# A change to a kernel

A Trainium2 kernel in raw Bass. Each change is traced through the code before it is run; then its result is given, and at the end why.

## The inputs

From the reference program:

~~~python
kernel_name = 'mk_seq_postln_d1_jaxref_r4_e78b05'
~~~

The reference program's inputs, by name, type and shape:

~~~text
L0_attn_x: float32 [2, 4096, 256]
L0_attn_w_q: float32 [256, 256]
L0_attn_w_k: float32 [256, 256]
L0_attn_w_v: float32 [256, 256]
L0_attn_g_q: float32 [16]
L0_attn_g_k: float32 [16]
L0_attn_w_o: float32 [256, 256]
L0_attn_b_o: float32 [256]
L0_attn_gamma: float32 [256]
L0_attn_beta: float32 [256]
L0_ffn_w_gate: float32 [704, 256]
L0_ffn_w_up: float32 [704, 256]
L0_ffn_w_down: float32 [256, 704]
~~~

## The kernel

This version passes the check below. Parts that the changes do not touch are left out, as marked.

~~~python
from contextlib import ExitStack
import numpy as np
import concourse.bass as bass
from concourse import mybir
F32 = mybir.dt.float32
FP16 = mybir.dt.float16
I32 = mybir.dt.int32
ALU = mybir.AluOpType
ACT = mybir.ActivationFunctionType
AX_X = mybir.AxisListType.X
P = 128
B, T, D = 2, 4096, 256
H, HD = 16, 16
F = 704
DC = D // P
BLK = 512
TB = BLK // P
NBLK = B * T // BLK
QB = T // BLK
KT = T // P
HG = 4
NG = H // HG
NS = TB * 2 * H
NUNIT = B * NG * QB
# ... lines 25 to 27 left out
NW = 2 * FT_FULL + 1
# ... lines 29 to 31 left out
EXPONENT = 0x7F800000
ROUNDER = 1.5 * 2.0 ** 22
TIE_DOWN = 1.0 - 2.0 ** -22
PAIRS = [(0, 0), (0, 1), (1, 0), (1, 1)]
HROWS = HD * len(PAIRS)
QK_UP = 2.0 ** 12
NPART = 2
NR = 2 * NPART
GROUPS = [4, 2] * 20 + [2, 2, 2, 2]
BANK = (0, 4)
C_BANK = 6
SUM_BANK = 7
NGRP = len(GROUPS)
FIRST = [sum(GROUPS[:g]) for g in range(NGRP)]
# ... lines 46 to 61 stand in the diff
PREP = {3 + 4 * i: i for i in range(9)}
LAST_SIG, LAST_HI = 3, 4
W_FIRST = 7
LAST = {9: 0, 11: 1, 13: "gates", 15: 2, 17: 3}
NTAIL = HG
LOOP_FROM = 2
BODY = 7
PT_BANKS = (7, 0, 1, 2)
# ... lines 70 to 78 stand in the diff
    def start(self, base):
        self.base, self.n = base, 0
# ... lines 81 to 86 left out
    def after(self, ins):
        self.need(self.mark(ins))
def bcast(ap, n):
    return ap.unsqueeze(len(ap.shape)).to_broadcast(list(ap.shape) + [n])
def build(nc, x, w_q, w_k, w_v, g_q, g_k, w_o, b_o, gamma, beta, w_gate, w_up, w_down, out):
    qd = nc.dram_tensor("q_parts", [B, NPART, D, T], FP16).ap()
# ... lines 93 to 99 stand in the diff
    with ExitStack() as ctx:
        def sb(name, shape, dt=F32):
            return ctx.enter_context(nc.sbuf_tensor(name, shape, dt))
        def sem(name):
            return ctx.enter_context(nc.semaphore(name))
        ps = ctx.enter_context(nc.psum_tensor("ps", [P, 8, 512], F32))
        idf = sb("idf", [P, P])
# ... lines 107 to 109 left out
        wo = sb("wo", [P, DC, D])
        wdot = sb("wdot", [P, DC, 2 * H])
        wtmp = sb("wtmp", [P, 2 * D])
        gqk = sb("gqk", [P, 2, HD])
# ... lines 114 to 116 left out
        wgu = sb("wgu", [P, NW, D])
        wdn = sb("wdn", [P, DC, F])
# ... lines 119 to 124 left out
        s_wdot = sem("s_wdot")
# ... lines 126 to 129 left out
        def carve(base, at, shape, dt=F32):
            words = int(np.prod(shape)) // (4 // mybir.dt.size(dt))
            ap = base[:, at:at + words]
            if dt != F32:
                ap = ap.bitcast(dt)
            names = "abc"[:len(shape)]
            if len(shape) > 1:
                ap = ap.rearrange(f"p ({' '.join(names)}) -> p {' '.join(names)}", **dict(zip(names, shape)))
            return ap
# ... lines 139 to 141 left out
        part = [carve(room, 6144 + 1024 * m, [TB, 2 * D], FP16) for m in range(NPART)]
# ... lines 143 to 146 left out
        xnT = sb("xnT", [P, DC, BLK])
        xT = sb("xT", [P, DC, BLK])
        last_pt = [carve((xT, xnT)[r // 2][:, :, :].rearrange("p c n -> p (c n)"), r % 2 * BLK, [2, BLK], FP16)
                   for r in range(NR)]
        vz = sb("vz", [P, 2, TB, D + 2 * H])
# ... lines 152 to 160 left out
        a_ev = sem("a_ev")
# ... lines 162 to 176 left out
        a_outv = sem("a_outv")
        a_last = sem("a_last")
# ... lines 179 to 185 stand in the diff
        b_in = [sem(f"b_in{i}") for i in range(2)]
        b_sc = sem("b_sc")
        b_act = sem("b_act")
        b_pv = sem("b_pv")
        b_ev = sem("b_ev")
        b_gq = sem("b_gq")
# ... lines 192 to 197 stand in the diff
        m_xn = sb("m_xn", [P, D])
        m_e = sb("m_e", [P, D])
# ... lines 200 to 202 left out
        m_xqT = sb("m_xqT", [P, DC, P])
# ... lines 204 to 214 left out
        l_f = sem("l_f")
# ... lines 216 to 229 left out
        l_out = sem("l_out")
        l_st = [sem(f"l_st{i}") for i in range(2)]
# ... lines 232 to 237 stand in the diff
        sg = carve(room, 4864, [F])
        hb = carve(room2, 0, [2, F])
        hq = carve(room2, 2 * F, [F])
        hqT = carve(room2, 3 * F, [FT_FULL + 1, P])
        x_xn = carve(room2, 3 * F + 768, [D])
        x_e = carve(room2, 3 * F + 1024, [D])
# ... lines 244 to 254 left out
        c_f = [sem(f"c_f{i}") for i in range(2)]
# ... lines 256 to 286 left out
        def wait(eng, s, v):
            if not isinstance(v, int) or v > 0:
                eng.wait_ge(s, v)
# ... lines 290 to 300 left out
        def units(fori, unit, before=lambda r: None):
# ... lines 302 to 309 left out
        def begins(j, g):
            return not isinstance(j, int) or j >= 1
        def ends(j, g):
            return not isinstance(j, int) or HG * j + g > HG
# ... lines 314 to 319 left out
        def _(sp):
# ... lines 321 to 323 left out
            sp.dma_start(xin[:, 0].rearrange("p (t d) -> p t d", t=TB), x_blk[0]).then_inc(a_x[0], 16)
# ... lines 325 to 331 left out
            for m, g in enumerate((g_q, g_k)):
                sp.dma_start(gqk[:, m, :], g.rearrange("(a d) -> a d", a=1).to_broadcast([P, HD])).then_inc(s_w, 16)
            sp.dma_start(wo[:, :, :], rows(w_o)).then_inc(s_w, 16)
            sp.dma_start(bo[:, :], b_o.rearrange("(a d) -> a d", a=1).to_broadcast([P, D])).then_inc(s_w, 16)
            sp.dma_start(xin[:, 1].rearrange("p (t d) -> p t d", t=TB), x_blk[1]).then_inc(a_x[1], 16)
            for i, w in enumerate((w_gate, w_up)):
                sp.dma_start(wgu[:, i * FT_FULL:(i + 1) * FT_FULL, :], rows(w[0:nf, :])).then_inc(s_ffn, 16)
                sp.dma_start(wgu[i * FR:(i + 1) * FR, NW - 1, :], w[nf:F, :]).then_inc(s_ffn, 16)
            sp.dma_start(wdn[:, :, :], rows(w_down)).then_inc(s_ffn, 16)
            def a_step(k, par):
# ... lines 342 to 347 left out
                if has(k + 2, 0, NBLK):
                    wait(sp, a_tr, 2 * (k + 1))
                    sp.dma_start(xin[:, par].rearrange("p (t d) -> p t d", t=TB), x_blk[k + 2]).then_inc(a_x[par], 16)
                def parts(r):
# ... lines 352 to 355 left out
                    dst = (qd, kd)[r % 2][m // QB, r // 2, :, bass.ds((m % QB) * BLK, BLK)]
                    sp.dma_start(dst.rearrange("(c r) t -> r c t", r=P), pt[:, 2 * r:2 * r + 2, :])\
                      .then_inc(a_out[r], 16)
                if has(m, 0, NBLK):
                    parts(0)
                    wait(sp, a_gT, m + 1)
                    sp.dma_start(gqd[m // QB, :, bass.ds((m % QB) * BLK, BLK)], gT[:, :]).then_inc(a_outg, 16)
                    parts(1)
                    parts(2)
                if has(n, 0, NBLK):
                    wait(sp, a_vg, n + 1)
                    for g in range(NG):
                        sp.dma_start(vd[n // QB, g, :, bass.ds((n % QB) * TB, TB), :],
                                     vz[:, 1 - par, :, g * HG * HD:(g + 1) * HG * HD]).then_inc(a_outv, 16)
                if has(m, 0, NBLK):
                    parts(3)
            def load_unit(j, g, par):
                b, i = j // QB, j % QB
                if isinstance(j, int) and j == 1 and g == 0:
                    for r in range(NR):
                        sp.wait_ge(a_out[r], 16 * NBLK)
                    sp.wait_ge(a_outv, 16 * NG * NBLK)
                    sp.wait_ge(a_outg, 16 * NBLK)
                for m, (pk, pq) in enumerate(PAIRS):
                    for hh in range(2):
                        o = hh * HROWS + m * HD
                        rows = slice(g * HG * HD, (g + 1) * HG * HD)
                        sp.dma_start(ks[o:o + HD, par],
                                     kd[b, pk, rows, :].rearrange("(w e d) t -> e d w t", w=2, e=2)[hh])\
                          .then_inc(b_in[par], 16)
# ... lines 386 to 392 stand in the diff
                m = NBLK - 1
                for r in range(NR):
                    sp.wait_ge(a_lastev, r + (2 if r > 1 else 1))
                    if r == 2:
                        sp.dma_start(gqd[m // QB, :, (m % QB) * BLK:(m % QB + 1) * BLK], gT[:, :]).then_inc(a_outg, 16)
                    dst = (qd, kd)[r % 2][m // QB, r // 2, :, (m % QB) * BLK:(m % QB + 1) * BLK]
                    sp.dma_start(dst.rearrange("(c r) t -> r c t", r=P), last_pt[r]).then_inc(a_out[r], 16)
# ... lines 400 to 410 stand in the diff
                sp.dma_start(out_tile[k], m_xo[:, par]).then_inc(l_st[par], 16)
            def unit(j, g):
                u, par = HG * j + g, g % 2
                b, i = j // QB, j % QB
                sp.wait_ge(b_ev, u + 1)
                sp.sem_inc(sp_pass, 1)
# ... lines 417 to 419 left out
                for h in range(HG):
                    sp.dma_start(gqb[32 * h:32 * h + 32, :],
                                 gqd[b, g * HG + h:g * HG + h + 1, bass.ds(i * BLK, BLK)]
                                 .to_broadcast([32, BLK])).then_inc(b_gq, 16)
                if begins(j, g):
                    k = u - HG
# ... lines 426 to 434 stand in the diff
                    load_unit(j, g + 1, 1 - par)
                else:
                    load_unit((j + 1) % (NUNIT // HG), 0, 1 - par)
# ... lines 438 to 451 stand in the diff
                sp.dma_start(out_tile[NT - NTAIL + k], xo[:, k % 2]).then_inc(c_st[k % 2], 16)
            for q in range(2):
# ... lines 454 to 456 left out
        def _(pool):
            pool.memset(idf[:, :], 0.0).then_inc(s_id0, 1)
            pool.wait_ge(s_id0, 1)
            pool.affine_select(out=idf[:, :], in_=idf[:, :], compare_op=ALU.not_equal, fill=1.0, base=0,
# ... lines 461 to 467 stand in the diff
                    return
                v = vz[:, par, :, 0:D].rearrange("p t (h d) -> p t h d", d=HD)
                wait(pool, a_gate, n + 1)
                pool.tensor_tensor(v, v, bcast(gate[:, :, H:2 * H], HD), ALU.mult).then_inc(a_vg, 1)
                wait(pool, a_hi, n + 1)
                wait(pool, a_pt, NR * n)
                pool.tensor_tensor(part[1], qk[par][:, :, :], part[0], ALU.subtract).then_inc(a_lo, 1)
            a_steps(pool.Fori, a_step)
            def unit(j, g):
                if begins(j, g):
# ... lines 478 to 483 stand in the diff
            def c_step(s, q4):
                kx, kh = s + 1, s - 1
                if has(kx, 0, NTAIL):
                    wait(pool, c_xinv, kx + 1)
                    wait(pool, c_xt, kx)
                    pool.tensor_tensor(blocks(x_xn), blocks(x1[:, kx % RING]),
# ... lines 490 to 501 left out
                if has(k, 0, NTAIL):
                    wait(pool, c_xl[q], 16 * (k // 4 + 1))
                    pool.tensor_tensor(xr[:, q], xr[:, q], bo[:, :], ALU.add).then_inc(c_xb, 1)
# ... lines 505 to 511 left out
        def _(act):
# ... lines 513 to 515 left out
            def high_part(n, par):
# ... lines 517 to 519 left out
                act.copy(part[0], qk[par][:, :, :]).then_inc(a_hi, 1)
            def a_step(k, par):
                n, m = k - 1, k - 2
                def parts(r):
# ... lines 524 to 527 left out
                def tile(t):
                    if has(k, 0, NBLK):
                        wait(act, a_qkv, TB * k + t + 1)
# ... lines 531 to 537 left out
                        act.copy(vz[:, par, t], ps[:, 6, 0:D + 2 * H]).then_inc(a_ev, 1)
                if has(k, 0, NBLK):
                    wait(act, a_tr, 2 * (k + 1))
                    wait(act, a_qkv, TB * k)
                    act.copy(xT[:, :, :], ps[:, 2:4, :]).then_inc(a_xT, 1)
# ... lines 543 to 557 left out
            def unit(j, g):
                u = HG * j + g
                for n in range(NGRP):
                    if isinstance(u, int) and u == 0:
                        if n == 4:
                            act.wait_ge(a_ss, NBLK)
                        if n == 6:
                            for r in range(NR):
                                act.wait_ge(a_out[r], 16 * (NBLK - 1))
                    c, m, o = (NGRP // 2 * g + n // 2) % RES_CYCS, GROUPS[n], BANK[n % 2]
                    act.wait_ge(b_sc, u * NGRP + n + 1)
                    act.activation(res[:, c, o:o + m, :], ps[:, o:o + m, :], ACT.Sigmoid,
                                   scale=2 * SHARP / QK_UP ** 2, bias=-2 * SHARP * THRESH).then_inc(b_act, 1)
# ... lines 571 to 585 left out
            def c_step(s, q4):
# ... lines 587 to 608 left out
                wait(act, c_ln, sum(1 for r in range(-3, s + 1) if has(r + 2, 0, NTAIL) or has(r - 3, 0, NTAIL)))
# ... lines 610 to 619 left out
        def _(dve):
            chain = Chain(dve, dve_step)
            mark, need, after = chain.mark, chain.need, chain.after
# ... lines 623 to 629 left out
            def quantize(dst, src, w):
# ... lines 631 to 643 left out
                return dve.tensor_tensor(dst.rearrange("p (n e) -> p n e", e=16), t3, bcast(scale, 16), ALU.mult)
            dve.wait_ge(s_w, 16 * WEIGHT_LOADS)
            for c in range(DC):
                after(dve.tensor_tensor(wtmp.rearrange("p (m h d) -> p m h d", m=2, d=HD),
                                        wqk[:, c, :].rearrange("p (m h d) -> p m h d", m=2, d=HD),
                                        gqk[:, :, :].unsqueeze(2).to_broadcast([P, 2, H, HD]), ALU.mult))
# ... lines 650 to 655 stand in the diff
                if K:
                    wait(dve, a_x[par], 16 * (k // 2 + 1))
                    for t in range(TB):
                        ins = dve.bn_stats(st[:, t, :], xin[:, par, t * D:(t + 1) * D])
                    d = mark(ins)
                if N:
# ... lines 662 to 667 stand in the diff
                    for t in range(TB):
                        ins = dve.bn_aggr(mv[:, t, :], st[:, t, :])
# ... lines 670 to 674 left out
                if K:
                    need(d)
                    e = mark(dve.tensor_scalar(sm[:, 0, NS:], mv[:, :, 1], LN_EPS, None, ALU.add))
# ... lines 678 to 683 stand in the diff
                                            sm[:, 1, NS + t:NS + t + 1], ALU.subtract, ALU.mult)
                ins.then_inc(a_xh, 1)
            def a_step(k, par):
                n, m, other = k - 1, k - 2, 1 - par
                if has(k, 0, NBLK):
                    wait(dve, a_tr, 2 * k + 1)
                    wait(dve, a_qkv, TB * k)
# ... lines 691 to 696 left out
                if has(n, 0, NBLK):
                    y = sm[:, 1, 0:NS]
                    dve.tensor_tensor(sm[:, 4, 0:NS].rearrange("p (t n) -> p t n", t=TB), vz[:, other, :, D:],
                                      y.rearrange("p (t n) -> p t n", t=TB), ALU.mult).then_inc(a_z, 1)
                    q3 = qk[other][:, :, :].rearrange("p t (n d) -> p (t n) d", d=HD)
                    dve.tensor_tensor(q3, q3, bcast(y, HD), ALU.mult).then_inc(a_qn, 1)
                if has(k + 1, 0, NBLK):
                    norm_x(k + 1, other)
                def parts(r):
# ... lines 706 to 710 left out
                if has(n, 0, NBLK):
# ... lines 712 to 714 left out
                    dve.tensor_scalar(gate.rearrange("p t n -> p (t n)"), sm[:, 5, 0:NS], 0.75, 0.25,
                                      ALU.mult, ALU.add).then_inc(a_gate, 1)
# ... lines 717 to 720 left out
            at = chain.n
# ... lines 722 to 730 left out
            def keep_last():
                for i, what in enumerate(LAST.values()):
                    dve.wait_ge(a_last, i + 1)
                    if what == "gates":
                        wait(dve, a_outg, 16 * (NBLK - 1))
# ... lines 736 to 739 left out
            def normalize(dst, src):
                after(dve.bn_stats(m_lst[:, :], src))
                dve.sem_inc(dve_pass, 1)
# ... lines 743 to 747 left out
            def to_grid(dst, src, w, scales, xn, e, t):
# ... lines 749 to 751 left out
                after(dve.tensor_scalar(scale, scale, 1 / 6, QUANT_EPS, ALU.mult, ALU.max))
                after(dve.reciprocal(inv, scale))
                after(dve.tensor_scalar(inv, inv, TIE_DOWN, None, ALU.mult))
                after(dve.tensor_tensor(xn3, src3, bcast(inv, 16), ALU.mult))
                after(dve.tensor_scalar(e.bitcast(I32), xn.bitcast(I32), EXPONENT, None, ALU.bitwise_and))
                after(dve.tensor_scalar(e, e, ROUNDER, ROUNDER, ALU.mult, ALU.max))
# ... lines 758 to 765 stand in the diff
                           .then_inc(l_hT, 1)
                    else:
                        dve.tensor_copy(m_hqT[:, 4, :], ps[:, C_BANK, 0:P])
                        dve.tensor_copy(m_hqT[0:FR, 5, :], ps[0:FR, C_BANK, P:2 * P]).then_inc(l_hT, 1)
            def end_tile(k, par):
                dve.wait_ge(l_D, k + 1)
                wait(dve, l_st[par], 16 * (k // 2))
                after_fin(dve.tensor_tensor(m_xo[:, par], ps[:, C_BANK, 0:D], m_x1[:, par], ALU.add), k)
                normalize(m_xo[:, par], m_xo[:, par]).then_inc(l_out, 1)
# ... lines 775 to 777 left out
            def begin_tile(k, par):
                x1 = m_x1[:, par]
                dve.wait_ge(l_P, k + 1)
                dve.wait_ge(l_xb, k + 1)
# ... lines 782 to 793 stand in the diff
                        dve.tensor_tensor(m_tg[:, cols], ps[:, C_BANK, 0:FH], m_sg[:, cols], ALU.mult)\
                           .then_inc(l_ge, 1)
                    else:
                        dve.wait_ge(l_G, 4 * k + p + 1)
# ... lines 798 to 811 stand in the diff
                    ins = dve.tensor_copy(wdnT[:, 2 * i:2 * i + 2, :].rearrange("p j n -> p (j n)"), ps[:, C_BANK, :])
                elif i == 2:
                    dve.tensor_copy(wdnT[:, 4, :], ps[:, C_BANK, 0:D])
                    ins = dve.tensor_copy(wdnT[0:FR, 5, :], ps[0:FR, C_BANK, D:2 * D])
                else:
# ... lines 817 to 819 left out
                    else:
                        for m in range(2):
                            dve.tensor_copy(wguT[:, c, m * F + 512:m * F + 640], ps[:, C_BANK, m * P:(m + 1) * P])
                        for m in range(2):
                            ins = dve.tensor_copy(wguT[:, c, m * F + 640:(m + 1) * F],
                                                  ps[:, C_BANK, 2 * P + m * FR:2 * P + (m + 1) * FR])
# ... lines 826 to 839 stand in the diff
                        dve.wait_ge(s_ffn, 16 * FFN_LOADS)
                    if g < 2:
                        for n in (range(0, W_FIRST), range(W_FIRST, DC + NW))[g]:
                            rows, w = (wdn[:, n, :], F) if n < DC else (wgu[:, n - DC, :], D)
# ... lines 844 to 849 left out
            at = [0]
# ... lines 851 to 860 left out
            def c_step(s, q4):
                kx, kl, kh, kf = s + 1, s + 2, s - 1, s - 3
                X, L, HH, FI, S = (has(k, 0, NTAIL) for k in (kx, kl, kh, kf, s))
# ... lines 864 to 867 left out
                if X:
                    wait(dve, c_x1, kx + 1)
                    wait(dve, c_xq, kx - 1)
                    dve.sem_inc(dve_pass, 1)
                    a = mark(dve.tensor_reduce(xsc, x1[:, kx % RING].rearrange("p (n e) -> p n e", e=16),
                                               AX_X, ALU.max, apply_absolute_value=True))
                if L:
                    wait(dve, c_r, kl + 1)
                    dve.sem_inc(dve_pass, 1)
# ... lines 877 to 886 left out
                if HH:
                    wait(dve, c_su, kh + 1)
                    wait(dve, c_hq, kh - 1)
                    dve.sem_inc(dve_pass, 1)
                    b = mark(dve.tensor_reduce(hsc, hk.rearrange("p (n e) -> p n e", e=16),
                                               AX_X, ALU.max, apply_absolute_value=True))
                if FI:
                    wait(dve, c_D, kf + 1)
                    wait(dve, c_st[p2], 16 * (kf // 2))
                    dve.tensor_tensor(xo[:, p2], ps[:, 1, 0:D], x1[:, kf % RING], ALU.add).then_inc(c_fin, 1)
# ... lines 897 to 899 left out
                if FI:
                    wait(dve, c_fin, kf + 1)
                    dve.sem_inc(dve_pass, 1)
# ... lines 903 to 906 left out
                if LN:
                    need(d)
                    dve.sem_inc(dve_pass, 1)
# ... lines 910 to 951 left out
                if X:
                    need(a)
                    dve.scalar_tensor_tensor(out=x_t, in0=x_t, scalar=ROUNDER, in1=x_e,
                                             op0=ALU.subtract, op1=ALU.subtract).then_inc(c_xt, 1)
# ... lines 956 to 963 left out
                if HH:
                    wait(dve, c_hxn, kh + 1)
                    dve.tensor_scalar(q_e[:, :].bitcast(I32), q_xn[:, :].bitcast(I32), EXPONENT, None,
                                      ALU.bitwise_and).then_inc(c_he, 1)
# ... lines 968 to 979 left out
                if HH:
# ... lines 981 to 985 left out
                    dve.scalar_tensor_tensor(out=q_t[:, :], in0=q_t[:, :], scalar=ROUNDER, in1=q_e[:, :],
                                             op0=ALU.subtract, op1=ALU.subtract).then_inc(c_ht, 1)
            tail_steps(c_step)
        @block.tensor
        def _(pe):
            def a_step(k, par):
                m = k - 2
                K, M = has(k, 0, NBLK), has(m, 0, NBLK)
                def parts(r):
# ... lines 995 to 1007 left out
                def gates():
                    if M:
                        wait(pe, a_gate, m + 1)
                        if K:
                            wait(pe, a_xT, k + 1)
                        for t in range(TB):
                            ins = pe.transpose(ps[0:H, GT_BANK, t * P:(t + 1) * P], gate[:, t, 0:H], idf[:, :])
                        ins.then_inc(a_gt, 1)
                def tile(t):
                    if K:
                        tok = slice(t * P, (t + 1) * P)
                        wait(pe, a_ev, TB * k + t - 1)
                        for c in range(DC):
                            pe.matmul(ps[:, 4 + t % 2, :], xnT[:, c, tok], wqk[:, c, :], start=c == 0, stop=c == DC - 1)
                        wait(pe, a_ev, TB * k + t)
# ... lines 1023 to 1062 left out
            pe.wait_ge(s_wdot, DC)
            a_steps(pe.Fori, a_step)
            def scores(n, par):
                for i in range(GROUPS[n]):
                    kt, h = divmod(FIRST[n] + i, HG)
                    o = h % 2 * HROWS
                    ins = pe.matmul(ps[:, BANK[n % 2] + i, :], ks[o:o + HROWS, par, h // 2, kt * P:(kt + 1) * P],
                                    qs[o:o + HROWS, par, h // 2, :], start=True, stop=True)
                ins.then_inc(b_sc, 1)
            def sums(kt, par, g):
                for h in range(HG):
# ... lines 1074 to 1086 stand in the diff
                    ins.then_inc(l_P, 1)
                elif what == "X":
                    pe.wait_ge(l_xq, k + 1)
                    wait(pe, l_fin, k)
                    for c in range(DC):
# ... lines 1092 to 1103 left out
            def end_piece(what, k):
# ... lines 1105 to 1109 left out
                elif what == "H1":
                    pe.wait_ge(l_hT, 2 * k + 1)
                    pe.transpose(c_ps[:, 0:P], m_hq[:, 4 * P:5 * P], idf[:, :])
                    pe.transpose(ps[0:FR, C_BANK, P:2 * P], m_hq[:, 5 * P:F], idf[:, :]).then_inc(l_H, 1)
                else:
                    half = int(what[1])
                    if half == 0:
                        pe.wait_ge(l_hT, 2 * k + 2)
                        pe.wait_ge(l_r, k + 1 if isinstance(k, int) and k == NT - NTAIL - 1 else k + 2)
# ... lines 1119 to 1124 left out
            def turn_weights(i):
                if i == 0:
                    pe.wait_ge(w_q_done, DC + NW)
# ... lines 1128 to 1141 left out
            def turn_last(i, what):
                wait(pe, a_lastev, i)
                if what == "gates":
                    pe.wait_ge(a_gate, NBLK)
                    for t in range(TB):
                        ins = pe.transpose(ps[0:H, C_BANK, t * P:(t + 1) * P], gate[:, t, 0:H], idf[:, :])
                else:
                    pe.wait_ge((a_hi, a_lo)[what // 2], NBLK)
# ... lines 1150 to 1156 left out
            def unit(j, g):
                u, par = HG * j + g, g % 2
                for n in range(NGRP):
                    pe.wait_ge(b_act, u * NGRP + n + 1)
                    if n + 2 < NGRP:
                        scores(n + 2, par)
                    else:
# ... lines 1164 to 1173 stand in the diff
                        begin_piece(BEGIN[n], u - HG)
                    if n in LAST and isinstance(u, int) and u == 0:
# ... lines 1176 to 1185 stand in the diff
            units(pe.Fori, unit)
            for n in END:
                end_piece(END[n], NT - NTAIL - 1)
            flat = ps[:, :, :].rearrange("p b n -> p (b n)")
            pe.wait_ge(b_ev, NUNIT + 1)
            pe.wait_ge(l_fin, NT - NTAIL)
            def c_step(s, q4):
                q2 = q4 % 2
# ... lines 1194 to 1203 left out
                if has(k, 0, NTAIL):
                    wait(pe, c_hq, k + 1)
                    wait(pe, c_hT, k)
                    for j in range(FT_FULL + 1):
                        w = P if j < FT_FULL else FR
                        o = 6 * 512 + j * P
                        ins = pe.transpose(flat[0:w, o:o + P], hq[:, j * P:j * P + w], idf[:, :])
# ... lines 1211 to 1220 stand in the diff
                    wait(pe, c_xq, kx + 1)
                    wait(pe, c_xT, kx)
                    for c in range(DC):
                        ins = pe.transpose(ps[:, 0, D + c * P:D + (c + 1) * P], xq[:, c * P:(c + 1) * P], idf[:, :])
# ... lines 1225 to 1236 left out
def kernel(**inputs):
# ... lines 1238 to 1241 left out
    for name in _INS:
        a = np.ascontiguousarray(inputs[name])
        arrays[f"in_{name}_dram"] = a
        args.append(nc.dram_tensor(f"in_{name}_dram", a.shape, mybir.dt.from_np(a.dtype), kind="ExternalInput").ap())
    args.append(nc.dram_tensor("out_0_dram", (B, T, D), F32, kind="ExternalOutput").ap())
# ... lines 1247 to 1249 left out
~~~

## The check

Each version is built for the chip and then run in the instruction-level simulator with its race detector on. The run must end, and the outputs must be finite and agree with the reference within bounds. A version can fail by a data race, a semaphore race, a deadlock, NaN or inf, wrong values, a read of memory that it has not written, or a refusal by the build. The simulator fills memory that was never written with NaN and refuses most reads of bytes that still belong to an earlier tile.

## Change 1, to the kernel above

~~~diff
--- before.py
+++ after.py
@@ -46,16 +46,30 @@
 CYC = 6
 RES_CYCS = 4
 assert sum(GROUPS) == KT * HG and NGRP % 4 == 0
-NIN = 2 * 2 * len(PAIRS) + 1
+NIN = 2 * 2 * len(PAIRS) + 2
 def sums_at(g):
     at = {0: [], 40: [29], 42: [30], 43: [31]}
     for c in range(10):
         if c:
             at[4 * c] = [3 * c - 1, 3 * c]
-        at[4 * c + 2] = [0, 1] if c == 0 else [3 * c + 1]
+        at[4 * c + 2] = [1, 0] if c == 0 else [3 * c + 1]
     return at.get(g, [])
+def split_at(n):
+    return [SPLIT.index(c) for c in SPLIT if 4 * c + 4 == n]
 assert sorted(k for g in range(NGRP) for k in sums_at(g)) == list(range(KT))
+SPLIT = [0, 1, 2, 4, 5, 6, 7, 8]
+NSPLIT = len(SPLIT)
+RES_UP = 2.0 ** 12
+V_TOP = 2.0 ** 22
+FIRST_KT = 1
+NST = 2 * HG
+def is_split(kt):
+    return kt % 3 == 0 and kt // 3 in SPLIT
 FH = F // 2
+SPLIT_POS = []
+for g in range(NGRP):
+    for i in split_at(g):
+        SPLIT_POS.append(sum(not is_split(k) for n in range(g + 1) for k in sums_at(n)) + len(SPLIT_POS))
 BEGIN = {7: "P", 19: "X", 23: "G0", 27: "G1", 31: "G2", 35: "G3"}
 END = {0: "H0", 3: "H1", 11: "D0", 15: "D1"}
 GATE_ACT = {25: 0, 29: 1}
@@ -70,9 +84,9 @@
 GT_BANK = 3
 WEIGHT_LOADS = 9
 FFN_LOADS = 5
-A_CHAIN = 14
+A_CHAIN = 16
 RING = 8
-L_CHAIN = 45
+L_CHAIN = 45 + NSPLIT
 class Chain:
     def __init__(self, eng, sem):
         self.eng, self.sem, self.base, self.n = eng, sem, 0, 0
@@ -93,7 +107,7 @@
     kd = nc.dram_tensor("k_parts", [B, NPART, D, T], FP16).ap()
     gqd = nc.dram_tensor("q_gates", [B, H, T], F32).ap()
     vd = nc.dram_tensor("v_gated", [B, NG, P, KT, HG * HD], F32).ap()
-    fd = nc.dram_tensor("fused_t", [B, D, T], F32).ap()
+    fd = nc.dram_tensor("fused_t", [B, 2, D, T], F32).ap()
     x_blk = x.rearrange("b (n t p) d -> (b n) p t d", t=TB, p=P)
     x_tile = x.rearrange("b (n p) d -> (b n) p d", p=P)
     out_tile = out.rearrange("b (n p) d -> (b n) p d", p=P)
@@ -179,7 +193,7 @@
         a_lastev = sem("a_lastev")
         ks = carve(room, 0, [2, 2, T], FP16)
         res = carve(room2, 0, [RES_CYCS, CYC, BLK])
-        vt = sb("vt", [P, 2, KT * HG * HD + HD])
+        vt = sb("vt", [P, 2, KT * HG * HD])
         qs = sb("qs", [P, 2, 2, BLK], FP16)
         gqb = sb("gqb", [P, BLK])
         fs = sb("fs", [P, BLK])
@@ -192,6 +206,29 @@
         b_st = sem("b_st")
         w_q_done = sem("w_q_done")
         sp_pass = sem("sp_pass")
+        vmx = wtmp[:, 0:NBLK * TB]
+        vp = carve(wtmp, 64, [2, HG, 2 * HD])
+        ones = wtmp[0:1, 320:448]
+        v_up, v_down, v_mx = (gqk[:, :, :].rearrange("p m d -> p (m d)")[:, i:i + 1] for i in range(3))
+        v_one = gqk[0:1, 1, 0:1]
+        vh = carve(xT[:, :, :].rearrange("p c n -> p (c n)"), 0, [2, NSPLIT, HG * 2 * HD], FP16)
+        wgu_flat = wgu[:, :, :].rearrange("p n d -> p (n d)")
+        wdn_flat = wdn[:, :, :].rearrange("p n d -> p (n d)")
+        xnT_flat = xnT[:, :, :].rearrange("p c n -> p (c n)")
+        r_hi = [carve(wgu_flat, 1024 * i, [HG * BLK], FP16) for i in range(2)]
+        r_lo = [carve(a, 0, [HG * BLK], FP16) for a in (wdn_flat, xnT_flat)]
+        m_f2 = carve(wgu_flat, 2048, [DC, P])
+        b_cv = sem("b_cv")
+        b_v = sem("b_v")
+        v_mxd = sem("v_mxd")
+        v_row = sem("v_row")
+        v_oned = sem("v_oned")
+        v_col = sem("v_col")
+        v_s = sem("v_s")
+        v_pad = sem("v_pad")
+        l_fs = sem("l_fs")
+        v_st = sem("v_st")
+        pool_pass = sem("pool_pass")
         m_x = sb("m_x", [P, D])
         m_f = sb("m_f", [P, DC, P])
         m_x1 = sb("m_x1", [P, 2, D])
@@ -232,6 +269,7 @@
         xr = carve(xT[:, :, :].rearrange("p c n -> p (c n)"), 0, [4, D])
         x1 = carve(room, 1024, [RING, D])
         ft = carve(xnT[:, :, :].rearrange("p c n -> p (c n)"), 0, [2, DC, P])
+        ft2 = carve(wgu_flat, 0, [2, DC, P])
         xq = carve(room, 3584, [D])
         xqT = carve(room, 3840, [2, DC, P])
         xo = carve(room, 4352, [2, D])
@@ -386,7 +424,8 @@
                         sp.dma_start(qs[o:o + HD, par],
                                      qd[b, pq, rows, bass.ds(i * BLK, BLK)]
                                      .rearrange("(w e d) t -> e d w t", w=2, e=2)[hh]).then_inc(b_in[par], 16)
-                sp.dma_start(vt[:, par, 0:KT * HG * HD], vd[b, g].rearrange("p k e -> p (k e)"))\
+                sp.dma_start(vt[:, par], vd[b, g].rearrange("p k e -> p (k e)")).then_inc(b_in[par], 16)
+                sp.dma_start(vp[:, par, :, 0:HD], vd[b, g, :, FIRST_KT, :].rearrange("p (h d) -> p h d", d=HD))\
                   .then_inc(b_in[par], 16)
             a_steps(sp.Fori, a_step)
             def store_last():
@@ -400,11 +439,13 @@
             def store_sums(j, g):
                 b, i = j // QB, j % QB
                 for h in range(HG):
-                    sp.dma_start(fd[b, (g * HG + h) * HD:(g * HG + h + 1) * HD, bass.ds(i * BLK, BLK)],
-                                 fs[32 * h:32 * h + HD, :]).then_inc(b_st, 16)
-            def load_sums(dst, j, t):
+                    for lo in range(2):
+                        o = 32 * h + lo * HD
+                        sp.dma_start(fd[b, lo, (g * HG + h) * HD:(g * HG + h + 1) * HD, bass.ds(i * BLK, BLK)],
+                                     fs[o:o + HD, :]).then_inc(b_st, 16)
+            def load_sums(dst, lo, j, t):
                 b, i = j // QB, j % QB
-                return sp.dma_start(dst, fd[b, :, bass.ds(i * BLK + t * P, P)].rearrange("(c r) t -> r c t", r=P))
+                return sp.dma_start(dst, fd[b, lo, :, bass.ds(i * BLK + t * P, P)].rearrange("(c r) t -> r c t", r=P))
             def store_out(k, par):
                 wait(sp, l_out, k + 1)
                 sp.sem_inc(sp_pass, 1)
@@ -426,9 +467,10 @@
                     wait(sp, l_r, k)
                     sp.sem_inc(sp_pass, 1)
                     sp.dma_start(m_x[:, :], x_tile[k]).then_inc(l_x, 16)
-                    sp.wait_ge(b_st, 16 * HG * u)
+                    sp.wait_ge(b_st, 16 * NST * u)
                     sp.sem_inc(sp_pass, 1)
-                    load_sums(m_f[:, :, :], j - 1, g).then_inc(l_f, 16)
+                    load_sums(m_f[:, :, :], 0, j - 1, g).then_inc(l_f, 16)
+                    load_sums(m_f2, 1, j - 1, g).then_inc(l_f, 16)
                 if first:
                     store_last()
                 if g < HG - 1:
@@ -438,14 +480,16 @@
                 if ends(j, g):
                     store_out(u - HG - 1, (g - 1) % 2)
             units(sp.Fori, unit)
+            sp.wait_ge(b_ev, NUNIT + 1)
+            store_sums(NUNIT // HG - 1, HG - 1)
+            sp.wait_ge(b_v, NUNIT + 1)
             for k in range(NTAIL):
                 sp.dma_start(xr[:, k], x_tile[NT - NTAIL + k]).then_inc(c_xl[k], 16)
-            sp.wait_ge(b_ev, NUNIT + 1)
-            store_sums(NUNIT // HG - 1, HG - 1)
-            sp.wait_ge(b_st, 16 * HG * NUNIT)
+            sp.wait_ge(b_st, 16 * NST * NUNIT)
             for k in range(NTAIL):
                 wait(sp, c_P, k - 1)
-                load_sums(ft[:, k % 2], NUNIT // HG - 1, k).then_inc(c_f[k % 2], 16)
+                load_sums(ft[:, k % 2], 0, NUNIT // HG - 1, k).then_inc(c_f[k % 2], 16)
+                load_sums(ft2[:, k % 2], 1, NUNIT // HG - 1, k).then_inc(c_f[k % 2], 16)
             store_out(NT - NTAIL - 1, (HG - 1) % 2)
             for k in range(NTAIL):
                 wait(sp, c_out, k + 1)
@@ -461,7 +505,44 @@
                                pattern=[[-1, P]], channel_multiplier=1).then_inc(s_id0, 1)
             pool.wait_ge(s_id0, 2)
             pool.tensor_copy(idb[:, :], idf[:, :]).then_inc(s_id, 1)
-            pool.memset(vt[:, :, KT * HG * HD:], 0.0).then_inc(b_ev, 1)
+            pool.wait_ge(s_wdot, DC)
+            pool.memset(vp[:, :, :, HD:], 0.0).then_inc(v_pad, 1)
+            pool.memset(ones, 1.0).then_inc(b_ev, 1)
+            def scale_values(j, g):
+                u, par = HG * j + g, g % 2
+                if isinstance(u, int) and u == 0:
+                    pool.wait_ge(v_s, 1)
+                    pool.wait_ge(v_pad, 1)
+                pool.wait_ge(b_in[par], 16 * NIN * (2 * j + g // 2 + 1))
+                pool.sem_inc(pool_pass, 1)
+                split = not isinstance(j, int) or j >= 1
+                ins = pool.tensor_scalar(vt[:, par], vt[:, par], v_up, None, ALU.mult)
+                if split:
+                    ins.then_inc(v_st, 1)
+                ins = pool.tensor_scalar(vp[:, par], vp[:, par], v_up, None, ALU.mult)
+                if not split:
+                    ins.then_inc(b_v, 1)
+                    return
+                v4 = vt[:, par].rearrange("p (k h d) -> p k h d", k=KT, h=HG)
+                parts = []
+                for i, n in ((0, 3), (3, 5)):
+                    k = 3 * SPLIT[i]
+                    two = vh[:, par, i:i + n].rearrange("p i (h m d) -> p i h m d", h=HG, m=2)
+                    parts.append((v4[:, k:k + 3 * n - 2:3], two[:, :, :, 0], two[:, :, :, 1]))
+                pool.wait_ge(v_st, 3 * (u - HG) + 1)
+                pool.sem_inc(pool_pass, 1)
+                for v, hi, lo in parts:
+                    ins = pool.tensor_scalar(v, v, 1 / RES_UP, None, ALU.mult)
+                ins.then_inc(v_st, 1)
+                pool.wait_ge(v_st, 3 * (u - HG) + 2)
+                pool.sem_inc(pool_pass, 1)
+                for v, hi, lo in parts:
+                    ins = pool.tensor_copy(hi, v)
+                ins.then_inc(v_st, 1)
+                pool.wait_ge(v_st, 3 * (u - HG) + 3)
+                for v, hi, lo in parts:
+                    ins = pool.tensor_tensor(lo, v, hi, ALU.subtract)
+                ins.then_inc(b_v, 1)
             def a_step(k, par):
                 n, par = k - 1, 1 - par
                 if not has(n, 0, NBLK):
@@ -478,6 +559,13 @@
                     k = HG * j + g - HG
                     pool.wait_ge(l_x, 16 * (k + 1))
                     pool.tensor_tensor(m_x[:, :], m_x[:, :], bo[:, :], ALU.add).then_inc(l_xb, 1)
+                    pool.wait_ge(l_f, 32 * (k + 1))
+                    pool.tensor_tensor(m_f[:, :, :], m_f[:, :, :], m_f2, ALU.add).then_inc(l_fs, 1)
+                if g < HG - 1:
+                    scale_values(j, g + 1)
+                else:
+                    scale_values(j + 1, 0)
+            scale_values(0, 0)
             units(pool.Fori, unit)
             def blocks(a):
                 return a.rearrange("p (n e) -> p n e", e=16)
@@ -650,6 +738,19 @@
                 dve.tensor_reduce(wdot[:, c, :], wtmp.rearrange("p (n d) -> p n d", d=HD),
                                   AX_X, ALU.add).then_inc(s_wdot, 1)
                 dve.wait_ge(s_wdot, c + 1)
+            after(dve.memset(vmx, 0.0))
+            def largest_value():
+                after(dve.tensor_reduce(v_mx, vmx[:, 0:TB], AX_X, ALU.max))
+                dve.tensor_scalar(v_mx, v_mx, 2.0 ** -100, None, ALU.max).then_inc(v_mxd, 1)
+                dve.wait_ge(v_row, 1)
+                after(dve.tensor_reduce(v_one, ps[0:1, C_BANK, 0:P], AX_X, ALU.max))
+                dve.tensor_scalar(v_one.bitcast(I32), v_one.bitcast(I32), EXPONENT, None, ALU.bitwise_and)\
+                   .then_inc(v_oned, 1)
+            def value_scales():
+                dve.wait_ge(v_col, 1)
+                dve.tensor_scalar(v_down, ps[:, C_BANK, P:P + 1], 1 / V_TOP, None, ALU.mult)
+                after(dve.reciprocal(v_up, ps[:, C_BANK, P:P + 1]))
+                dve.tensor_scalar(v_up, v_up, V_TOP, None, ALU.mult).then_inc(v_s, 1)
             def inverse_roots(k, par, n):
                 K, N = has(k, 0, NBLK), has(n, 0, NBLK)
                 c0, c1 = (0 if N else NS), (NS + TB if K else NS)
@@ -662,6 +763,11 @@
                     wait(dve, a_ev, TB * (n + 1))
                     dve.tensor_reduce(sm[:, 0, 0:NS], sq.rearrange("p t (n d) -> p (t n) d", d=HD), AX_X, ALU.add)\
                        .then_inc(a_ss, 1)
+                    after(dve.tensor_reduce(vmx[:, TB:2 * TB], vz[:, par, :, 0:D], AX_X, ALU.max,
+                                            apply_absolute_value=True))
+                    after(dve.tensor_tensor(vmx[:, 0:TB], vmx[:, 0:TB], vmx[:, TB:2 * TB], ALU.max))
+                    if isinstance(n, int) and n == NBLK - 1:
+                        largest_value()
                 if K:
                     need(d)
                     dve.sem_inc(dve_pass, 1)
@@ -678,6 +784,8 @@
                 need(e)
                 v, y, ha, tmp = (sm[:, i, c0:c1] for i in range(4))
                 rsqrt(y, v, ha, tmp)
+                if isinstance(n, int) and n == NBLK - 1:
+                    value_scales()
             def norm_x(k, par):
                 for t in range(TB):
                     ins = dve.tensor_scalar(xh[:, t, :], xin[:, par, t * D:(t + 1) * D], mv[:, t, 0:1],
@@ -758,8 +866,8 @@
                 after(dve.tensor_tensor(t, xn, e, ALU.add))
                 after(dve.tensor_tensor(t, t, e, ALU.subtract))
                 return dve.tensor_tensor(dst.rearrange("p (n e) -> p n e", e=16), t3, bcast(scale, 16), ALU.mult)
-            def end_transposes(k):
-                for half in range(2):
+            def end_transposes(k, halves=(0, 1)):
+                for half in halves:
                     dve.wait_ge(l_H, 2 * k + half + 1)
                     if half == 0:
                         dve.tensor_copy(m_hqT[:, 0:4, :].rearrange("p j n -> p (j n)"), ps[:, C_BANK, :])\
@@ -782,12 +890,15 @@
                 dve.tensor_tensor(x1, ps[:, C_BANK, 0:D], m_x[:, :], ALU.add).then_inc(l_r, 1)
                 dve.wait_ge(l_r, k + 1)
                 after(normalize(x1, x1))
+            def begin_quantize(k, par):
+                x1 = m_x1[:, par]
                 wait(dve, l_X, k)
                 to_grid(m_xq[:, :], x1, D, m_xs, m_xn[:, :], m_e[:, :], m_t[:, :]).then_inc(l_xq, 1)
-            def gates(k):
+            def turned(k):
                 dve.wait_ge(l_X, k + 1)
                 dve.tensor_copy(m_xqT[:, :, :].rearrange("p c n -> p (c n)"), ps[:, C_BANK, 0:D]).then_inc(l_xT, 1)
-                for p in range(4):
+            def gates(k, pieces):
+                for p in pieces:
                     cols = slice(p % 2 * FH, (p % 2 + 1) * FH)
                     if p < 2:
                         dve.wait_ge(l_sg, 2 * k + p + 1)
@@ -798,14 +909,25 @@
                         dve.wait_ge(l_ge, 4 * k + p)
                         dve.tensor_tensor(m_hb[:, cols], ps[:, C_BANK, 0:FH], m_tg[:, cols], ALU.mult)\
                            .then_inc(l_ge, 1)
+            def hidden(k):
                 dve.wait_ge(l_ge, 4 * k + 4)
                 wait(dve, l_H, 2 * k)
                 to_grid(m_hq[:, :], m_hb[:, :], F, q_s[:, 0], q_xn[:, :], q_e[:, :], q_t[:, :]).then_inc(l_hq, 1)
             def end_unit(u):
                 dve.wait_ge(b_gq, 16 * HG * (u + 1))
-                wait(dve, b_st, 16 * HG * u)
+                wait(dve, b_st, 16 * NST * u)
                 dve.wait_ge(b_pv, (u + 1) * KT)
-                dve.tensor_tensor(fs[:, :], ps[:, SUM_BANK, :], gqb[:, :], ALU.mult).then_inc(b_ev, 1)
+                dve.scalar_tensor_tensor(out=fs[:, :], in0=ps[:, SUM_BANK, :], scalar=v_down, in1=gqb[:, :],
+                                         op0=ALU.mult, op1=ALU.mult).then_inc(b_ev, 1)
+            def split_results(u, g, i):
+                n = 4 * SPLIT[i]
+                r = res[:, (NGRP // 2 * g + n // 2) % RES_CYCS, 0:HG, :].rearrange("p h n -> p (h n)")
+                if i >= 2:
+                    dve.wait_ge(b_pv, u * KT + SPLIT_POS[i - 2] + 1)
+                dve.wait_ge(b_act, u * NGRP + n + 1)
+                after(dve.tensor_scalar(r_hi[i % 2], r, RES_UP, None, ALU.mult))
+                dve.scalar_tensor_tensor(out=r_lo[i % 2], in0=r, scalar=RES_UP, in1=r_hi[i % 2],
+                                         op0=ALU.mult, op1=ALU.subtract).then_inc(b_cv, 1)
             def keep_weights(i):
                 dve.wait_ge(c_wt, i + 1)
                 if i < 2:
@@ -826,14 +948,27 @@
                 ins.then_inc(c_wev, 1)
             def unit(j, g):
                 u = HG * j + g
-                if ends(j, g):
-                    end_transposes(u - HG - 1)
                 if begins(j, g):
-                    begin_tile(u - HG, g % 2)
-                if ends(j, g):
-                    end_tile(u - HG - 1, (g - 1) % 2)
-                if begins(j, g):
-                    gates(u - HG)
+                    k, par = u - HG, g % 2
+                    if ends(j, g):
+                        end_transposes(k - 1, (0,))
+                    split_results(u, g, 0)
+                    if ends(j, g):
+                        end_transposes(k - 1, (1,))
+                    split_results(u, g, 1)
+                    begin_tile(k, par)
+                    split_results(u, g, 2)
+                    begin_quantize(k, par)
+                    if ends(j, g):
+                        end_tile(k - 1, 1 - par)
+                    split_results(u, g, 3)
+                    turned(k)
+                    split_results(u, g, 4)
+                    for p in range(4):
+                        gates(k, (p,))
+                        if p < 3:
+                            split_results(u, g, 5 + p)
+                    hidden(k)
                 if isinstance(j, int) and j == 0:
                     if g == 0:
                         keep_last()
@@ -1074,13 +1209,23 @@
                     n = kt * HG + h
                     q = max(i for i in range(NGRP) if FIRST[i] <= n)
                     r = res[:, (NGRP // 2 * g + q // 2) % RES_CYCS, BANK[q % 2] + n - FIRST[q], :]
-                    ins = pe.matmul(ps[32 * h:32 * h + 32, SUM_BANK, :], vt[:, par, n * HD:n * HD + 32], r,
-                                    start=kt == 0, stop=kt == KT - 1, skip_group_check=True)
+                    if kt == FIRST_KT:
+                        v, o = vp[:, par, h, :], 2 * HD
+                    else:
+                        v, o = vt[:, par, n * HD:(n + 1) * HD], HD
+                    ins = pe.matmul(ps[32 * h:32 * h + o, SUM_BANK, :], v, r,
+                                    start=kt == FIRST_KT, stop=kt == KT - 1, skip_group_check=True)
+                ins.then_inc(b_pv, 1)
+            def split_sums(i, par):
+                for part in (r_hi[i % 2], r_lo[i % 2]):
+                    for h in range(HG):
+                        ins = pe.matmul(ps[32 * h:32 * h + 32, SUM_BANK, :], vh[:, par, i, 32 * h:32 * h + 32],
+                                        part[:, h * BLK:(h + 1) * BLK], start=False, stop=False, skip_group_check=True)
                 ins.then_inc(b_pv, 1)
             c_ps = ps[:, C_BANK, :]
             def begin_piece(what, k):
                 if what == "P":
-                    pe.wait_ge(l_f, 16 * (k + 1))
+                    pe.wait_ge(l_fs, k + 1)
                     wait(pe, l_hT, 2 * k)
                     for c in range(DC):
                         ins = pe.matmul(c_ps[:, 0:D], m_f[:, c, :], wo[:, c, :], start=c == 0, stop=c == DC - 1)
@@ -1164,10 +1309,17 @@
                         if n + 2 == NGRP:
                             pe.wait_ge(b_in[1 - par], 16 * NIN * (2 * j + (g + 1) // 2 + 1))
                         scores(n + 2 - NGRP, 1 - par)
+                    split = not isinstance(j, int) or j >= 1
                     for kt in sums_at(n):
-                        if kt == 0:
+                        if kt == FIRST_KT:
                             pe.wait_ge(b_ev, u + 1)
-                        sums(kt, par, g)
+                            pe.wait_ge(b_v, u + 1)
+                        if not (split and is_split(kt)):
+                            sums(kt, par, g)
+                    for i in split_at(n):
+                        if split:
+                            pe.wait_ge(b_cv, (u - HG) * NSPLIT + i + 1)
+                            split_sums(i, par)
                     if n in END and ends(j, g):
                         end_piece(END[n], u - HG - 1)
                     if n in BEGIN and begins(j, g):
@@ -1176,10 +1328,15 @@
                         turn_last(list(LAST).index(n), LAST[n])
                     if n in PREP and isinstance(j, int) and j == 0 and g == 2:
                         turn_weights(PREP[n])
+            pe.wait_ge(a_ev, TB * NBLK)
+            pe.wait_ge(v_mxd, 1)
+            pe.transpose(ps[0:1, C_BANK, 0:P], v_mx, idf[:, :]).then_inc(v_row, 1)
+            pe.wait_ge(b_ev, 1)
+            pe.wait_ge(v_oned, 1)
+            pe.matmul(ps[:, C_BANK, P:P + 1], ones, v_one, start=True, stop=True).then_inc(v_col, 1)
             pe.wait_ge(a_evA, 3 * (NBLK - 1))
             pe.wait_ge(a_evD, NBLK - 1)
             pe.wait_ge(a_gT, NBLK - 1)
-            pe.wait_ge(a_ev, TB * NBLK)
             pe.wait_ge(b_in[0], 16 * NIN)
             scores(0, 0)
             scores(1, 0)
@@ -1211,10 +1368,12 @@
                     ins.then_inc(c_H, 1)
                 kp = s + 3
                 if has(kp, 0, NTAIL):
-                    wait(pe, c_f[1 - q2], 16 * (kp // 2 + 1))
+                    wait(pe, c_f[1 - q2], 32 * (kp // 2 + 1))
                     wait(pe, c_r, kp)
-                    for c in range(DC):
-                        ins = pe.matmul(ps[:, 0, 0:D], ft[:, 1 - q2, c, :], wo[:, c, :], start=c == 0, stop=c == DC - 1)
+                    for i in range(2 * DC):
+                        src, c = (ft, ft2)[i // DC], i % DC
+                        ins = pe.matmul(ps[:, 0, 0:D], src[:, 1 - q2, c, :], wo[:, c, :],
+                                        start=i == 0, stop=i == 2 * DC - 1)
                     ins.then_inc(c_P, 1)
                 kx = s + 1
                 if has(kx, 0, NTAIL):
~~~

### Trace

1. Hunks in order.
 - Constants: NIN 17→18, `sums_at(2)` is [1, 0], new `split_at`, `SPLIT`, `SPLIT_POS`; A_CHAIN 16, L_CHAIN 53.
 - `fd` gains a dimension of 2; `vt` loses its pad.
 - Aliases: `vmx`, `vp`, `ones` in `wtmp`; `v_up`, `v_down`, `v_mx`, `v_one` in `gqk`; `vh` in `xT`; `r_hi`, `m_f2`, `ft2` in `wgu`; `r_lo` in `wdn` and `xnT`. Eleven semaphores.
 - sp: a `vp` load, eight stores per unit, two sum loads per tile, tail order.
 - pool: pad memsets, `scale_values`, the `m_f` add.
 - DVE: `largest_value`, `value_scales`, reordered unit with `split_results`, `end_unit` with `v_down`.
 - PE: FIRST_KT start, `split_sums`, the scale transpose and matmul in bank 6, four-matmul tail sum.

2. Aliases in words. `wtmp` has 512: `vmx` is 0..63 (NBLK*TB = 16*4), `vp` 64..319 (2*4*32), `ones` 320..447. Disjoint. `gqk` flat has 32: columns 0, 1, 2 and 16. `wgu_flat` has 11*256 = 2816: `r_hi` 0..2047, `m_f2` 2048..2303. `wdn_flat` has 1408, `r_lo[0]` takes 1024; `xnT` and `xT` have 1024 each, filled by `r_lo[1]` and `vh` (2*8*128 halves). All fit.

3. Early owners of `wtmp`. DVE's last reduce increments `s_wdot`; pool does `pool.wait_ge(s_wdot, DC)` before its memsets, and DVE has waited for `c + 1` before `memset(vmx)`. `gqk` is read only by the multiplies feeding those reduces. The `vp` DMA writes columns 0:HD and the memset HD:, so the bytes differ. Closed.

4. Can the scale handshake deadlock? DVE stops at `dve.wait_ge(v_row, 1)` with n = 15. From the shared parity of k and n in `inverse_roots`, that is step k = 16, before DVE's evictions for m = 14. PE must finish its step 16 first. Its printed gate wait is `a_gate, m + 1` = 15, given in DVE step 15. The four parts have four banks (7, 0, 1, 2) and the gates bank 3, so evictions of m = 13 suffice; the exact waits are left out. After that, the new PE lines stand before `wait_ge(a_evD, NBLK - 1)`, so they do not wait for DVE's blocked evictions. Placed after it, they would have hung. Closed on the printed lines.

5. Bank 6 there. PE waits `a_ev, TB * NBLK`, so ACT has read the last values. The transpose of [128,1] gives row 0, 0:P; DVE reduces it, masks the exponent and raises `v_oned`; only then the K=1 matmul writes column P. `ones` is covered by `b_ev` 1. DVE's reads in `value_scales` precede the `a_qn` multiply of n = 15, which `a_hi` 16 needs before `turn_last` writes bank 6. Ordered. The -0 and zero cases are held off by the 2^-100 floor.

6. `vmx` itself: the reduce waits for `a_ev` of n, and pool changes `vz` only after `a_gate`, which DVE raises later. The two `after` calls per full step match A_CHAIN +2; the extra ones occur only for an int n of 15, in an unrolled step. `chain.start` callers are left out.

7. Load counts. K and Q DMAs: 4*2*2 = 16, plus `vt` and `vp`, = 18 = NIN. Pool waits `16 * NIN * (2j + g//2 + 1)`: u = 0 gives 1 set on parity 0, u = 1 gives 1 on parity 1, u = 64 gives 33 on parity 0; sp issues 64 loads plus the wrapped one, 33 on parity 0. `b_v` reaches 65, and the tail waits `NUNIT + 1` = 65.

8. Pool split. `v4[:, 0:7:3]` is kt 0, 3, 6; `12:25:3` is 12, 15, 18, 21, 24: exactly 3*SPLIT. `v_st` gets three per unit from u = 4, and the waits 3(u-4)+1, +2, +3 each follow one. Each dependent pool instruction has a wait, as the Trainium skill's GPSIMD Engine Reference asks where cores differ. `vp` scaling in the split branch has no increment of its own. Is it unordered for PE? Each Q7 core works through its share of one instruction before the next, and `b_v` comes from a later instruction completed on all eight cores. Closed. Pads: 0 times `v_up` stays 0, after `v_pad`.

9. `vh` against the old contents of `xT`. First write is for u = 4; pool waits `b_in[0]`, and `load_unit(1, 0)` issues those loads after `sp.wait_ge(a_out[r], 16 * NBLK)`. So `last_pt` has been stored. `r_lo[1]` in `xnT` follows by `b_act` of unit 4, whose scores need the same loads. `r_hi` and `r_lo[0]`: DVE passed `c_wt` in unit 2. `m_f2`: sp waited `b_ev` 5, after DVE's `end_unit(3)`.

10. Result slots. GROUPS 4,2 put kt 3c in group 4c, items 0..3, so `0:HG` holds it. PE takes split c at n = 4c+4. ACT reuses the slot at group 4c+8, whose scores PE issues at iteration 4c+6, after waiting `b_cv`. DVE's read is therefore done. The slot index has period 88 mod 4 = 0 across j, so loop trips agree.

11. `b_pv`: 24 plain plus 8 split = 32 = KT. SPLIT_POS: by n = 4 the plain ones are 1 and 2 (kt 3 is split), so SPLIT_POS[0] = 2 and the third increment is split 0. DVE waits position+1 before reusing `r_hi[i % 2]`; for i = 0, 1 the previous `end_unit` waited for all 32.

12. Accumulation. FIRST_KT = 1 comes first at n = 2 with M = 32 and start; its quadrant is 32h. The PSUM page says `first_mm` clears only bank × written quadrants, so the four heads do not clear each other. Later M = 16 writes and the M = 32 split writes add onto set bits, rows 16..31 beginning at 0. kt 31 at n = 43 stops. In j = 0 the low rows stay 0, so `fs` low rows are finite.

13. Values. v scaled below 2^23, then /4096 below 2^11; r*4096 at most 4096: both within fp16. Product scale is 1 again. `vh` layout (h m d) puts high at 32h, low at 32h+16, matching `o = 32 * h + lo * HD` and the sum of both `fd` planes. Exponent-only scales are exact.

14. DVE order against PE in a unit. H0 (n=0), split 0 needed at 4; H1 (3), split 1 at 8; P (7) then `begin_tile`; split 2 at 12; D0 (11) needs `l_r` k+1, given by `begin_tile`; `end_tile` after D1 (15); split 3 reads group 16, needed at 20; X (19) needs `l_xq` and `l_fin`, both before; split 4 at 24; gate 0 after ACT 25; split 5 at 28; gate 1 after ACT 29; split 6 at 32; G2 (31); split 7 at 36; G3 (35). No wait points forward. L_CHAIN +8 matches one `after` per split.

15. Sums path. NST = 8 stores, `b_st` 128 per unit at every waiter. `l_f` 32(k+1); pool adds, `l_fs` k+1 releases P; the reload waits `l_r` k, after PE's read. Tail: `ft2` 0..511 overwrites `r_hi[0]` after `b_ev` 65, so PE has finished; `c_f` 32 per pair, reload after `c_P` k-1. `xr` waits `b_v` 65, after the last `vh` write.

16. Operands. Pool touches SBUF only; DVE's fused multiply has one PSUM tensor; split matmuls are fp16 by fp16. SBUF shrinks slightly. The semaphore total cannot be formed.

17. Nothing found fails. The riskiest access is DVE's res read in `split_results` against ACT's reuse, closed by `pe.wait_ge(b_cv, ...)` at 4c+4 before scores 4c+8; the next is the `v_row` handshake, closed by its place before the `a_evD` wait. The forecast is a pass, with remaining doubt in left-out PE and chain lines.

Verdict before the run: it passes the check (chance of passing: 79 in 100).

### Result

The version passed the check. It also gave the right result on a Trainium2 chip.

## Why change 1 passed

A near version deadlocked:

~~~text
DeadlockException: Deadlock detected!
simulate(): machine quiescent with 23 timeline(s) still parked — deadlock:
  core 0 I-13027: parked on SemWait { wait: SyncWait { sync_type: semaphore, id: 149, ant_name: Some("v_row"), wait_mode: sem_ge_imm, wait_value: Some(1), wait_reg: None }, receive_overhead_ns: 7 }
  core 0 I-24625: parked on SemWait { wait: SyncWait { sync_type: semaphore, id: 126, ant_name: Some("a_evD"), wait_mode: sem_ge_imm, wait_value: Some(15), wait_reg: None }, receive_overhead_ns: 12 }
[cut]
~~~

From that version to this one:

~~~diff
--- before.py
+++ after.py
@@ -229,4 +229,5 @@
         l_fs = sem("l_fs")
         v_st = sem("v_st")
+        pool_pass = sem("pool_pass")
         m_x = sb("m_x", [P, D])
         m_f = sb("m_f", [P, DC, P])
@@ -514,4 +515,5 @@
                     pool.wait_ge(v_pad, 1)
                 pool.wait_ge(b_in[par], 16 * NIN * (2 * j + g // 2 + 1))
+                pool.sem_inc(pool_pass, 1)
                 split = not isinstance(j, int) or j >= 1
                 ins = pool.tensor_scalar(vt[:, par], vt[:, par], v_up, None, ALU.mult)
@@ -529,8 +531,10 @@
                     parts.append((v4[:, k:k + 3 * n - 2:3], two[:, :, :, 0], two[:, :, :, 1]))
                 pool.wait_ge(v_st, 3 * (u - HG) + 1)
+                pool.sem_inc(pool_pass, 1)
                 for v, hi, lo in parts:
                     ins = pool.tensor_scalar(v, v, 1 / RES_UP, None, ALU.mult)
                 ins.then_inc(v_st, 1)
                 pool.wait_ge(v_st, 3 * (u - HG) + 2)
+                pool.sem_inc(pool_pass, 1)
                 for v, hi, lo in parts:
                     ins = pool.tensor_copy(hi, v)
@@ -1325,15 +1329,15 @@
                     if n in PREP and isinstance(j, int) and j == 0 and g == 2:
                         turn_weights(PREP[n])
+            pe.wait_ge(a_ev, TB * NBLK)
+            pe.wait_ge(v_mxd, 1)
+            pe.transpose(ps[0:1, C_BANK, 0:P], v_mx, idf[:, :]).then_inc(v_row, 1)
+            pe.wait_ge(b_ev, 1)
+            pe.wait_ge(v_oned, 1)
+            pe.matmul(ps[:, C_BANK, P:P + 1], ones, v_one, start=True, stop=True).then_inc(v_col, 1)
             pe.wait_ge(a_evA, 3 * (NBLK - 1))
             pe.wait_ge(a_evD, NBLK - 1)
             pe.wait_ge(a_gT, NBLK - 1)
-            pe.wait_ge(a_ev, TB * NBLK)
-            pe.wait_ge(v_mxd, 1)
-            pe.transpose(ps[0:1, C_BANK, 0:P], v_mx, idf[:, :]).then_inc(v_row, 1)
             pe.wait_ge(b_in[0], 16 * NIN)
             scores(0, 0)
-            pe.wait_ge(b_ev, 1)
-            pe.wait_ge(v_oned, 1)
-            pe.matmul(ps[:, C_BANK, P:P + 1], ones, v_one, start=True, stop=True).then_inc(v_col, 1)
             scores(1, 0)
             units(pe.Fori, unit)
~~~

The easiest break is the scale handshake at the end of the first phase. In `largest_value`, called for n = `NBLK - 1` (likely in step 16, since the caller is left out), DVE raises `v_mxd` and stops at `dve.wait_ge(v_row, 1)`. Its own eviction of block m = 14 would be the fifteenth `a_evD` and would stand later in that step; that increment is in left-out lines, so this is inferred from the name and from the message below.

PE is the only writer of `v_row`. Here it runs `pe.wait_ge(a_ev, TB * NBLK)`, `pe.wait_ge(v_mxd, 1)` and `pe.transpose(ps[0:1, C_BANK, 0:P], v_mx, idf[:, :]).then_inc(v_row, 1)` before `pe.wait_ge(a_evD, NBLK - 1)`. DVE is released and can reach its evictions.

The near version put the `a_evD` wait first. Its message shows exactly this pair: I-13027 parked on `v_row` for 1, I-24625 on `a_evD` for 15. Each increment lay behind the other wait. The message names no engines, but the code places them. The `pool_pass` lines bear on neither semaphore.

Bank 6 stays ordered by `a_ev` 64, then `v_row`, then `v_oned` before the `v_one` matmul. The deciding rule comes from the code and the message: an engine's stream is in order, so a wait holds back every increment behind it.

The trace in hindsight. The forecast was right. Step 4 decided it: it placed DVE's stop before the m = 14 evictions and said that the PE lines after the `a_evD` wait "would have hung", which the near version's message bears out.

Recounted: 18 loads, 33 on parity 0, 24 + 8 = 32 sums, `b_st` 128 per unit, the slot reuse at group 4c+8.

Steps 4 and 6 rest partly on left-out lines: the caller of `inverse_roots`, PE's full step and `chain.start`. Step 3 does not order the first `vp` load against DVE's early use of `wtmp`; the call for unit 0 is not printed. The pass settles these for the simulator, and the chip run gave right values.

To carry over. When a change adds a two-way handshake between engines at the border of two phases, list for each side the waits that stand before its increment. Check that none needs an increment which the other engine issues only after its own handshake wait.
